# A change to a kernel

A Trainium2 kernel in raw Bass. Each change is traced through the code before it is run; then its result is given, and at the end why.

## The inputs

The reference program's inputs, by name, type and shape:

~~~text
x: float32 [8, 128, 128]
ctx_1024: float32 [8, 128, 128]
mask_BxSxS2_ik1: int32 [8, 128, 128]
L0_attn_w_q: float32 [16, 64, 128]
L0_attn_w_k: float32 [16, 64, 128]
L0_attn_w_v: float32 [16, 64, 128]
L0_attn_w_o: float32 [128, 1024]
L0_xattn_Wq: float32 [128, 128]
L0_xattn_bq: float32 [128]
L0_xattn_Wk: float32 [128, 128]
L0_xattn_bk: float32 [128]
L0_xattn_Wv: float32 [128, 128]
L0_xattn_bv: float32 [128]
L0_xattn_Wo: float32 [128, 128]
L0_xattn_bo: float32 [128]
L0_ffn_router_w: float32 [8, 128]
L0_ffn_w_gate: float32 [8, 256, 128]
L0_ffn_w_up: float32 [8, 256, 128]
L0_ffn_w_down: float32 [8, 128, 256]
~~~

## The kernel

This version passes the check below. Parts that the changes do not touch are left out, as marked.

~~~python
from contextlib import ExitStack
import concourse.bass as bass
from concourse import mybir
F32 = mybir.dt.float32
F32R = mybir.dt.float32r
BF16 = mybir.dt.bfloat16
I32 = mybir.dt.int32
ALU = mybir.AluOpType
ACT = mybir.ActivationFunctionType
AX_X = mybir.AxisListType.X
P = 128
EPS = 1e-5
# ... lines 13 to 16 left out
def spread(ap, axis, count):
    wide = ap.unsqueeze(axis)
    shape = list(wide.shape)
    shape[axis] = count
    return wide.broadcast_to(shape)
def build_decoder(nc, x, xT, ctxT, mask, wqT, wkT, wvT, woT, cwqT, cwkT, cwvT, cwoT, cbq, cbk, cbv, cbo,
                  parts, routerT, gateT, upT, down, out):
    B, S, D = x.shape
    H, DQ = 16, 64
    HC, DC = 16, 8
    E = routerT.shape[1]
    F = gateT.shape[1] // E
    NG = H // 4
    FB = F // P
    KB = E * FB
    CH = 256
    NCH = B * S // CH
    TB = CH // P
# ... lines 35 to 41 stand in the diff
    assert (S, D, H * DQ, HC * DC) == (P, P, 1024, D)
    with ExitStack() as ctx:
        def sb(name, shape, dt=F32):
            return ctx.enter_context(nc.sbuf_tensor(name, shape, dt))
        def sem(name):
            return ctx.enter_context(nc.semaphore(name))
        x_tok = sb("x_tok", [P, B, D])
        xT_all = sb("xT_all", [P, (B + 2) * S])
        ctxT_all = sb("ctxT_all", [P, (B + 2) * S])
        mask_add = sb("mask_add", [P, B, S], BF16)
        raw = sb("raw", [P, 2 * E * F])
        w_raw = raw[:, 0:3 * H * DQ].rearrange("p (a c) -> p a c", a=3)
        gu_raw = raw[:].rearrange("p (a c) -> p a c", a=2)
# ... lines 55 to 59 left out
        cwq_sb = sb("cwq_sb", [P, 4, P])
# ... lines 61 to 63 left out
        cbq_sb = sb("cbq_sb", [P, 4])
# ... lines 65 to 67 left out
        gu_hi = sb("gu_hi", [P, 2, E * F], F32R)
        gu_lo = sb("gu_lo", [P, 2, E * F], F32R)
        down_sb = sb("down_sb", [P, KB, D])
# ... lines 71 to 75 left out
        qkT = sb("qkT", [P, 2, H // 2, 2 * S])
        v_sb = sb("v_sb", [P, H, DQ + 1])
        nmax_s = sb("nmax_s", [P, H])
        masked_s = sb("masked_s", [P, 2, 4, S])
        probs_s = sb("probs_s", [P, 2, 4, S])
        probsT_s = sb("probsT_s", [P, 2, 4, S])
# ... lines 82 to 87 left out
        x1 = sb("x1", [P, D])
# ... lines 89 to 92 left out
        x1T = sb("x1T", [P, S])
# ... lines 94 to 97 left out
        q_f = sb("q_f", [P, 4, S])
# ... lines 99 to 105 left out
        probs_c = sb("probs_c", [P, 2, 4, S])
        probsT_c = sb("probsT_c", [P, 2, 4, S])
        rsum_c = sb("rsum_c", [P, HC])
        ccat = sb("ccat", [P, HC, DC])
        ccatT = sb("ccatT", [P, S])
        res2 = sb("res2", [P, D])
        stat2 = sb("stat2", [P, 6])
        mv2 = sb("mv2", [P, 4])
        x2_cur = sb("x2_cur", [P, D])
        x2T_cur = sb("x2T_cur", [P, S])
        x2_all = sb("x2_all", [P, B, D])
        x2T_hi = sb("x2T_hi", [P, B * S], F32R)
        x2T_lo = sb("x2T_lo", [P, B * S], F32R)
        logits = sb("logits", [P, B, E])
        r_m = sb("r_m", [P, 4, B])
        r_a = sb("r_a", [P, 6, B, E])
# ... lines 122 to 131 stand in the diff
        keep1, keep2, hot1, hot2, s2 = [
            free_s[:, 2 * TB * D + i * B * E:2 * TB * D + (i + 1) * B * E].rearrange("p (b e) -> p b e", b=B)
            for i in range(5)]
        stat3 = sb("stat3", [P, TB, 6])
        mv3 = sb("mv3", [P, TB, 4])
        bank = [ctx.enter_context(nc.psum_tensor(f"bank{i}", [P, 512], F32)) for i in range(8)]
# ... lines 138 to 148 stand in the diff
        stored = sem("stored")
        consts = sem("consts")
        mask_set = sem("mask_set")
# ... lines 152 to 154 left out
        gu_split = sem("gu_split")
# ... lines 156 to 160 left out
        maxed = {k: sem(f"maxed_{k}") for k in "sc"}
        exped = {k: sem(f"exped_{k}") for k in "sc"}
        turned = {k: sem(f"turned_{k}") for k in "sc"}
        turned_evac = {k: sem(f"turned_evac_{k}") for k in "sc"}
# ... lines 165 to 167 left out
             "ctx_ready ctx_copied mask_ready ck_proj cv_proj ck_evac cv_evac x1T_ps x1T_evac cq_proj cq_evac k_hi_done "
             "q_hi_done x1bo_done stack_k stack_q rec_c ccat_norm").split()]
        (ccatT_ps, ccatT_evac, wo_c, res2_done, stat2_done, aggr2_done, var2_done, pow2_done, x2_ready, x2T_ps,
# ... lines 171 to 180 stand in the diff
        def wait_apart(eng, *waits):
            waits = [(s, v if isinstance(v, int) else eng.snap(eng.to_reg(v), min_val=0)) for s, v in waits]
            eng.wait_ge(consts, 2)
            for s, v in waits:
                wait(eng, s, v)
        def slots(eng, slot):
            slot(0, 0, True, False, False)
            slot(1, 1, True, True, False)
            with eng.Fori(1, B // 2) as pair:
                slot(pair * 2, 0, True, True, True)
                slot(pair * 2 + 1, 1, True, True, True)
            slot(B, 0, False, True, True)
            slot(B + 1, 1, False, False, True)
        block = ctx.enter_context(nc.Block())
        @block.sync
        def _(sp):
# ... lines 197 to 206 left out
            sp.dma_start(cbrow[:, 0, :], cbv.rearrange("(a d) -> a d", a=1).broadcast_to([P, D])).then_inc(ld_cw, 16)
            sp.dma_start(cbrow[:, 1, :], cbo.rearrange("(a d) -> a d", a=1).broadcast_to([P, D])).then_inc(ld_cw, 16)
# ... lines 209 to 213 left out
            sp.dma_start(down_sb[:], down).then_inc(ld_down, 16)
            for c in range(NCH):
                for tb in range(TB):
                    b = c * TB + tb
                    sp.wait_ge(y_ready, b + 1)
                    sp.dma_start(out[b], y_out[:, tb, :]).then_inc(stored, 16)
            sp.wait_ge(stored, 16 * B)
        @block.gpsimd
        def _(pool):
# ... lines 223 to 239 left out
            for e in range(E):
                last = pool.memset(pos[:, :, e:e + 1], float(e - E))
# ... lines 242 to 257 left out
            def slot(n, odd, do_self, do_cross, do_post):
# ... lines 259 to 266 left out
                if do_self:
                    pool.wait_ge(ld_gu, 32)
                    raw = gu_raw[:, :, bass.ds(n * WP, WP)]
# ... lines 270 to 272 left out
                    pool.tensor_tensor(lo, raw, hi.bitcast(F32), ALU.subtract).then_inc(gu_split, 1)
# ... lines 274 to 279 left out
                if do_post:
                    wait_apart(pool, (x2_ready, l + 1))
# ... lines 282 to 284 left out
                    pool.tensor_copy(hi, x2T_cur[:]).then_inc(x2_split, 1)
                    wait_apart(pool, (x2_split, 2 * l + 1))
                    pool.tensor_tensor(lo, x2T_cur[:], hi.bitcast(F32), ALU.subtract).then_inc(x2_split, 1)
                if do_self:
                    wait_apart(pool, (maxed["c"], NG * n), (mask_set, 1))
# ... lines 290 to 294 left out
            for c in range(NCH):
                for tb in range(TB):
                    pool.wait_ge(var3_done, c * TB + tb + 1)
# ... lines 298 to 300 left out
        def _(act):
            act.dma_start(w_raw[:, 1, :], wkT).then_inc(ld_wk, 16)
            act.dma_start(ctxT_all[:, 0:B * S], ctxT).then_inc(ld_ctx, 16)
            act.dma_start(xT_all[:, 2 * S:B * S], xT[:, 2 * S:B * S]).then_inc(ld_xT_rest, 16)
            act.dma_start(mask_all, mask.rearrange("b q t -> q b t")).then_inc(ld_mask, 16)
            act.dma_start(x_tok[:], x.rearrange("b q d -> q b d")).then_inc(ld_x, 16)
            for i, cols in W_PARTS:
                act.wait_ge((ld_wq, ld_wk, ld_wv)[i], 16)
                act.activation(w_hi[:, i, cols], w_raw[:, i, cols], ACT.Copy, scale=W_SCALE[i]).then_inc(w_hi_done, 1)
            def exp(kind, g, n):
                masked, probs, nmax = (masked_s, probs_s, nmax_s) if kind == "s" else (masked_c, probs_c, nmax_c)
                act.wait_ge(maxed[kind], NG * n + g + 1)
                wait(act, turned[kind], NG * n + g - 1)
                for i in range(4):
# ... lines 315 to 320 stand in the diff
                    act.wait_ge(qk_proj, 4 * n + p + 1)
                    act.copy(qkT[:, :, p, :], (SA, SB_)[p % 2][:].rearrange("p (a c) -> p a c", a=2)).then_inc(qk_evac, 1)
                def evac_x1T():
                    act.wait_ge(x1T_ps, m + 1)
                    act.copy(x1T[:], TB_[:, 0:S]).then_inc(x1T_evac, 1)
                def round_q():
                    if do_cross:
                        act.wait_ge(cq_evac, m + 1)
                        wait(act, stack_q, m)
                        act.activation(q_hi[:], q_f[:], ACT.Copy, scale=part[:, 0:1]).then_inc(q_hi_done, 1)
# ... lines 331 to 337 stand in the diff
                        exp(*order[i])
                first = isinstance(n, int) and n == 0
                def evac_k(a):
                    wait(act, stack_k, n)
# ... lines 342 to 344 left out
                    for c in range(2):
                        s = 2 * a + c
                        last = act.activation(k_f[:, s, :], k_banks(first)[a][:, c * 2 * S:(c + 1) * 2 * S], ACT.Identity,
                                              bias=cb[:, 1, s:s + 1])
                    last.then_inc(ck_evac, 1)
                def round_k():
                    act.wait_ge(ck_evac, n + 2)
                    act.activation(k_hi[:], k_f[:], ACT.Copy, scale=part[:, 1:2]).then_inc(k_hi_done, 2)
                if do_self and not odd:
# ... lines 354 to 361 left out
                    if do_cross:
                        evac_x1T()
                    for p in range(4, 7):
                        evac_qk(p)
# ... lines 366 to 378 stand in the diff
                        act.wait_ge(ones_set, 1)
                    evac_v(0, OS)
                    at(1)
                    if odd:
                        round_q()
                    evac_v(1, TC)
# ... lines 385 to 387 left out
                if do_self and not odd:
                    round_k()
                for i in range(len(order) + 1):
                    if 2 <= i < len(order):
                        at(i)
                    if i and order[i - 1][0] == "c" and do_cross:
                        g = order[i - 1][1]
# ... lines 395 to 414 stand in the diff
            dve.memset(cv[:], 1.0).then_inc(ones_set, 1)
            dve.wait_ge(ones_set, 1)
            for done, (i, cols) in enumerate(W_PARTS):
                dve.wait_ge(w_hi_done, done + 1)
# ... lines 419 to 425 stand in the diff
                    waits.append((mask_ready, n + 1))
# ... lines 427 to 442 stand in the diff
                r = rsum_s[:, 4 * g:4 * g + 4]
                dve.reciprocal(r, o[:, :, DQ]).then_inc(rec_s, 1)
                dve.wait_ge(rec_s, NG * n + g + 1)
                dve.tensor_tensor(cat[:, g], o[:, :, 0:DQ], spread(r, 2, DQ),
                                  ALU.mult).then_inc(cat_norm, 1)
            def evac_catT(a, n):
                dve.wait_ge(catT_ps, 2 * n + a + 1)
                dve.tensor_copy(catT[:, 4 * a:4 * a + 4, :].rearrange("p c t -> p (c t)"), TC[:]).then_inc(catT_evac, 1)
            def statistics(res, stat, mv, sems, n):
                res_done, stat_done, aggr_done, var_done = sems
                dve.wait_ge(res_done, n + 1)
                dve.bn_stats(stat, res).then_inc(stat_done, 1)
                wait_apart(dve, (stat_done, n + 1))
# ... lines 456 to 468 stand in the diff
                    dve.scalar_tensor_tensor(out=q_stack[:], in0=q_f[:], scalar=part[:, 2:3], in1=q_hi[:].bitcast(F32),
                                             op0=ALU.mult, op1=ALU.add).then_inc(stack_q, 1)
                if odd:
                    at(0, group_max)
# ... lines 473 to 478 stand in the diff
                    dve.wait_ge(wo_c, l + 1)
# ... lines 480 to 490 stand in the diff
                    dve.wait_ge(ld_cw, 160)
                    wait(dve, mixed["c"], NG * m)
                    for a in range(2):
                        last = dve.tensor_tensor(cv[:, a * HC:(a + 1) * HC, 0:DC],
# ... lines 495 to 517 stand in the diff
                if do_self and not odd:
                    dve.wait_ge(k_hi_done, n + 2)
                    wait(dve, scored["c"], NG * n)
                    dve.scalar_tensor_tensor(out=k_stack[:], in0=k_f[:], scalar=part[:, 3:4], in1=k_hi[:].bitcast(F32),
                                             op0=ALU.mult, op1=ALU.add).then_inc(stack_k, 2)
                if do_self:
                    dve.wait_ge(wo_s, n + 1)
                    dve.wait_ge(ld_x, 16)
                    dve.tensor_tensor(res1[:], OS[:, 0:D], x_tok[:, bass.ds(n, 1), :].rearrange("p a d -> p (a d)"),
                                      ALU.add).then_inc(res1_done, 1)
                    statistics(res1[:], stat1[:], mv1, (res1_done, stat1_done, aggr1_done, var1_done), n)
                if do_cross:
                    o = OC[:, 0:HC * (DC + 1)].rearrange("p (h v) -> p h v", h=HC)
                    dve.wait_ge(mixed["c"], NG * m + NG)
                    dve.reciprocal(rsum_c[:], o[:, :, DC]).then_inc(rec_c, 1)
                    dve.wait_ge(rec_c, m + 1)
                    dve.tensor_tensor(ccat[:], o[:, :, 0:DC], spread(rsum_c[:], 2, DC),
                                      ALU.mult).then_inc(ccat_norm, 1)
                if do_self:
                    dve.wait_ge(pow1_done, n + 1)
                    wait(dve, x1T_ps, n)
                    wait(dve, x1bo_done, n)
                    dve.tensor_scalar(x1[:], res1[:], mv1[:, 0:1], mv1[:, 3:4], ALU.subtract,
                                      ALU.mult).then_inc(x1_ready, 1)
            slots(dve, slot)
            steps = [0]
# ... lines 544 to 549 stand in the diff
            d1, d2, t, u, e1, e2 = (r_a[:, i] for i in range(6))
            def wide(v):
                return spread(v, 2, E)
            tt = dve.tensor_tensor
            dve.wait_ge(logit_evac, B)
            def one_hot(dst, scores, top):
                step(tt(dst, scores, wide(top), ALU.is_equal))
                step(tt(dst, dst, pos[:], ALU.mult))
                step(dve.tensor_reduce(i1, dst, AX_X, ALU.min))
                step(tt(dst, pos[:], wide(i1), ALU.is_equal))
            def far(dst, diff, top):
                step(dve.scalar_tensor_tensor(out=dst, in0=s, scalar=-1.0, in1=s, op0=ALU.mult, op1=ALU.max))
                step(tt(dst, dst, wide(top), ALU.max))
# ... lines 563 to 569 left out
            step(dve.tensor_reduce(z1, s2[:], AX_X, ALU.max))
            step(tt(d2, s, wide(z1), ALU.subtract))
            far(keep2[:], d2, z1)
            step(tt(d2, s2[:], wide(z1), ALU.subtract))
            dve.engine_nop().then_inc(r_exp_in, 1)
            one_hot(hot2[:], s2[:], z1)
            dve.wait_ge(r_exp, 1)
            step(tt(e1, e1, keep1[:], ALU.mult))
            step(tt(e2, e2, keep2[:], ALU.mult))
            step(dve.tensor_reduce(z1, e1, AX_X, ALU.add))
            step(dve.tensor_reduce(z2, e2, AX_X, ALU.add))
            step(dve.reciprocal(z1, z1))
# ... lines 582 to 603 stand in the diff
            def statistics_of_y(c, tb):
                b = c * TB + tb
                dve.wait_ge(combined, (c * E + E - 1) * TB + tb + 1)
                dve.bn_stats(stat3[:, tb, :], acc[:, tb, :]).then_inc(stat3_done, 1)
                dve.wait_ge(stat3_done, b + 1)
                dve.bn_aggr(mv3[:, tb, 0:2], stat3[:, tb, :]).then_inc(aggr3_done, 1)
                dve.wait_ge(aggr3_done, b + 1)
                dve.tensor_scalar(mv3[:, tb, 2:3], mv3[:, tb, 1:2], EPS, None, ALU.add).then_inc(var3_done, 1)
            def normalise_y(c, tb):
                b = c * TB + tb
                dve.wait_ge(pow3_done, b + 1)
                wait(dve, stored, 16 * TB * c)
# ... lines 616 to 633 stand in the diff
                (wh, wl), (xh, xl) = w, xs
# ... lines 635 to 645 stand in the diff
                    rows, toks = slice(64 * (h % 2), 64 * (h % 2) + 64), slice(half * S, (half + 1) * S)
# ... lines 647 to 654 stand in the diff
                rows = slice(32 * j, 32 * j + 32)
                for i in range(4):
# ... lines 657 to 665 stand in the diff
                last.then_inc(turned[kind], 1)
            def mix_s(g, n):
                pe.wait_ge(turned_evac["s"], NG * n + g + 1)
                if g == 0:
                    pe.wait_ge(v_evac, 2 * n + 2)
                else:
                    pe.wait_ge(cat_norm, NG * n + g)
                for i, h in enumerate(GROUPS[g]):
                    last = pe.matmul(OS[:, i * (DQ + 1):(i + 1) * (DQ + 1)], probsT_s[:, g % 2, i, :], v_sb[:, h, :],
                                     start=True, stop=True)
                last.then_inc(mixed["s"], 1)
            def mix_c(j, m, half):
                pe.wait_ge(turned_evac["c"], NG * m + j + 1)
                for i in range(4):
                    h = 4 * j + i
                    last = pe.matmul(OC[:, h * (DC + 1):(h + WIDE) * (DC + 1)], probsT_c[:, j % 2, i, :],
                                     cv[:, half * HC + h:half * HC + h + WIDE, :].rearrange("p h v -> p (h v)"),
                                     start=True, stop=True)
                last.then_inc(mixed["c"], 1)
            def turn_cat(a, n):
                pe.wait_ge(cat_norm, NG * n + 2 * a + 2)
                for i in range(4):
                    g, half = 2 * a + i // 2, i % 2
                    last = pe.transpose(TC[:, i * P:(i + 1) * P],
                                        cat[:, g, 2 * half:2 * half + 2, :].rearrange("p h v -> p (h v)"), ident[:])
                last.then_inc(catT_ps, 1)
            def slot(n, odd, do_self, do_cross, do_post):
                m, l = n - 1, n - 2
                first = isinstance(n, int) and n == 0
                def project_qk(p):
# ... lines 696 to 704 left out
                    cols = slice(p * P, (p + 1) * P)
                    for a in range(2):
                        last = split_product(b[:, a * 2 * S:(a + 1) * 2 * S], (w_hi[:, a, cols], w_lo[:, a, cols]),
                                             (x_hi[:], x_lo[:]))
                    last.then_inc(qk_proj, 1)
                def project_v(c):
# ... lines 711 to 713 left out
                    if c == 0:
                        wait(pe, res1_done, n)
                    elif not odd and not first:
                        pe.wait_ge(ck_evac, n + 2)
                    cols, toks = slice(c * 512, (c + 1) * 512), slice(odd * S, (odd + 1) * S)
                    pe.matmul(b[:], x_hi[:, toks], w_hi[:, 2, cols], start=True, stop=False)
                    pe.matmul(b[:], x_hi[:, toks], w_lo[:, 2, cols], start=False, stop=False)
                    pe.matmul(b[:], x_lo[:, toks], w_hi[:, 2, cols], start=False, stop=True).then_inc(v_proj, 1)
                def turn_ccat():
                    pe.wait_ge(ccat_norm, l + 1)
                    pe.transpose(TB_[:, 0:S], ccat[:].rearrange("p h v -> p (h v)"), ident[:]).then_inc(ccatT_ps, 1)
                def project_out_c():
                    pe.wait_ge(ccatT_evac, l + 1)
                    pe.matmul(OC[:, 0:D], ccatT[:], cwo_sb[:], start=True, stop=True).then_inc(wo_c, 1)
                def turn_x1():
# ... lines 729 to 731 left out
                    pe.transpose(TB_[:, 0:S], x1[:], ident[:]).then_inc(x1T_ps, 1)
                def turn_x2():
                    pe.wait_ge(x2_ready, l + 1)
                    pe.transpose(OC[:, 0:S], x2_cur[:], ident[:]).then_inc(x2T_ps, 1)
                def project_kc(a):
# ... lines 737 to 740 left out
                    for c in range(2):
                        s = 2 * a + c
                        last = split_product(b[:, c * 2 * S:(c + 1) * 2 * S], (cwk_hi[:, s, :], cwk_lo[:, s, :]),
                                             (ctx_hi[:], ctx_lo[:]))
                    last.then_inc(ck_proj, 1)
                def project_vc():
                    pe.wait_ge(x1T_evac, m + 1)
                    pe.wait_ge(ctx_copied, m + 2)
                    for a in range(2):
                        last = pe.matmul(TB_[:, a * D:(a + 1) * D], ctx_cur[:, a * S:(a + 1) * S], cwv_sb[:], start=True,
                                         stop=True)
                    last.then_inc(cv_proj, 2)
                def project_qc():
                    pe.wait_ge(x1T_evac, m + 1)
# ... lines 755 to 771 stand in the diff
                        project_qk(1)
                        if not first:
# ... lines 774 to 793 stand in the diff
                        project_qk(7)
                    score(0)
                    score(1)
                    if do_self:
# ... lines 798 to 802 left out
                            pe.wait_ge(ck_evac, 2)
                else:
                    score(0)
# ... lines 806 to 815 stand in the diff
                        project_v(1)
                    if do_cross:
                        project_qc()
                        project_vc()
                for i in range(len(order) + 1):
                    score(i + 2)
                    if not do_cross and i < len(order) and live[order[i][0]]:
                        keep_warm(5)
                    if i < len(order) and live[order[i][0]]:
                        if i == 1 and do_cross:
                            pe.wait_ge(x1T_evac, m + 1)
                            if odd:
                                pe.wait_ge(cv_evac, m + 2)
                        if i == 2 and do_self:
# ... lines 830 to 836 stand in the diff
                            pe.wait_ge(logit_evac, l + 1)
                        if kind == "s":
                            mix_s(g, row)
                        else:
# ... lines 841 to 849 stand in the diff
                        pe.wait_ge(catT_evac, 2 * n + 2)
                        if first:
                            pe.wait_ge(ld_wo, 16)
                        for k in range(2 * NG):
                            last = pe.matmul(OS[:, 0:D], catT[:, k, :], wo_sb[:, k, :], start=(k == 0),
# ... lines 855 to 892 stand in the diff
    from concourse.bass_utils import run_bass_kernel_spmd
    a = {k: np.asarray(v) for k, v in inputs.items()}
    B, S, D = a["x"].shape
    w_o = a["L0_attn_w_o"]
    H, DQ, _ = a["L0_attn_w_q"].shape
    E, F, _ = a["L0_ffn_w_gate"].shape
    order = [h for group in head_order(H) for h in group]
    wo_rows = w_o.T.reshape(H, DQ, D)[order].reshape(H * DQ // P, P, D)
    down = a["L0_ffn_w_down"].transpose(0, 2, 1).reshape(E * F // P, P, D)
    row = np.arange(P)
    stack = 8 * (4 * (row // 32) + np.arange(4)[:, None]) + row % 8
    r = row % 32 // 8
# ... lines 905 to 936 left out
~~~

## The check

Each version is built for the chip and then run in the instruction-level simulator with its race detector on. The run must end, and the outputs must be finite and agree with the reference within bounds. A version can fail by a data race, a semaphore race, a deadlock, NaN or inf, wrong values, a read of memory that it has not written, or a refusal by the build. The simulator fills memory that was never written with NaN and refuses most reads of bytes that still belong to an earlier tile.

## Change 1, to the kernel above

~~~diff
--- before.py
+++ after.py
@@ -35,7 +35,16 @@
     WP = E * F // B
     GROUPS = head_order(H)
     ORDER = [("s", 0), ("s", 1), ("s", 2), ("c", 0), ("s", 3), ("c", 1), ("c", 2), ("c", 3)]
+    CROSS_ONLY = [("c", j) for j in range(4)]
     AT_X2, AT_LOGITS, AT_CAT, AT_OUT = 1, 2, (3, 6), 7
+    AT_X2_LAST, AT_LOGITS_LAST = 0, 0
+    FILL = {(B, "ccat"): [0], (B, "out"): [1], (B, "x1"): [2], (B, "q"): [3, 4], (B, 0): [5, 6], (B, 1): [7],
+            (B, 2): [8], (B, 3): [9], (B, 4): [10, 11], (B + 1, "ccat"): [12], (B + 1, "out"): [13, 14],
+            (B + 1, 0): [15]}
+    assert sum(FILL.values(), []) == list(range(KB))
+    def fill(n, place, work):
+        for k in FILL.get((n, place), ()) if isinstance(n, int) else ():
+            work(k)
     W_PARTS = [(0, slice(0, 512)), (1, slice(0, 512)), (0, slice(512, 1024)), (1, slice(512, 1024)), (2, slice(0, 1024))]
     W_SCALE = (DQ ** -0.5, 1.0, 1.0)
     WIDE = 10
@@ -122,10 +131,9 @@
         pos = sb("pos", [P, B, E])
         dense_w = sb("dense_w", [P, B, E])
         w_cur = sb("w_cur", [P, TB, E])
-        NS = 3
-        NH = 4
-        silu = probs_s[:].rearrange("p a h t -> p (a h t)")[:, 0:NS * CH].rearrange("p (a t) -> p a t", a=NS)
-        hid = masked_s[:].rearrange("p a h t -> p (a h t)").rearrange("p (a t) -> p a t", a=NH)
+        NS = 4
+        silu = probs_s[:].rearrange("p a h t -> p (a h t)").rearrange("p (a t) -> p a t", a=NS)
+        hid = [raw[:].rearrange("p (k t) -> p k t", k=KB), qkT[:].rearrange("p a k t -> p (a k) t")]
         free_s = probsT_s[:].rearrange("p a h t -> p (a h t)")
         acc = free_s[:, 0:TB * D].rearrange("p (a d) -> p a d", a=TB)
         y_out = free_s[:, TB * D:2 * TB * D].rearrange("p (a d) -> p a d", a=TB)
@@ -138,11 +146,13 @@
         SA, SB_, SC, TA, TB_, TC, OS, OC = bank
         SCORES = (SA, SB_, SC)
         TURNED = (TA, TB_, TC)
+        def q_bank(do_self):
+            return SC if do_self else SB_
         def k_banks(first):
             return (OC, SC) if first else (SC, TC)
-        PLACE = {group: i for i, group in enumerate(ORDER)}
-        GU_BANK = bank[0:4]
-        Y_BANK = [bank[4], bank[6]]
+        Y_BANK = [TA, TB_, OS]
+        def gu_bank(i):
+            return (OS, TC, SC)[i % 3] if i < KB else (SA, SB_, SC, TC)[i % 4]
         ld_xT, ld_xT_rest, ld_wq, ld_wk, ld_wv, ld_x, ld_ctx, ld_mask, ld_wo, ld_cw, ld_gu, ld_down = [
             sem(f"ld_{n}") for n in "xT xT_rest wq wk wv x ctx mask wo cw gu down".split()]
         cw_ready = sem("cw_ready")
@@ -171,10 +181,14 @@
          x2T_evac, logit_ps, logit_evac, x2_split) = [sem(n) for n in (
              "ccatT_ps ccatT_evac wo_c res2_done stat2_done aggr2_done var2_done pow2_done x2_ready x2T_ps "
              "x2T_evac logit_ps logit_evac x2_split").split()]
-        (r_step, r_exp_in, r_exp, dense_ready, w_cur_set, acc_set, gated, silued, hid_done, down_ps, combined, chained,
+        (r_step, r_exp_in, r_exp, dense_ready, w_cur_set, acc_set, gated, silued, gate_done, hid_done, down_ps, combined, chained,
          stat3_done, aggr3_done, var3_done, pow3_done, y_ready) = [sem(n) for n in (
-             "r_step r_exp_in r_exp dense_ready w_cur_set acc_set gated silued hid_done down_ps combined chained "
+             "r_step r_exp_in r_exp dense_ready w_cur_set acc_set gated silued gate_done hid_done down_ps combined chained "
              "stat3_done aggr3_done var3_done pow3_done y_ready").split()]
+        def groups(n, do_self):
+            return [(k, g, n if k == "s" else n - 1) for k, g in (ORDER if do_self else CROSS_ONLY)]
+        def banks(i, do_self):
+            return (SCORES[i % 3], TURNED[i % 3]) if do_self else (SCORES[i % 2], TURNED[i % 2])
         def wait(eng, s, value):
             if not isinstance(value, int) or value > 0:
                 eng.wait_ge(s, value)
@@ -315,6 +329,14 @@
                     last = act.activation(probs[:, g % 2, i, :], masked[:, g % 2, i, :], ACT.Exp, scale=-1.0,
                                           bias=nmax[:, 4 * g + i:4 * g + i + 1])
                 last.then_inc(exped[kind], 1)
+            def gate(i):
+                act.wait_ge(gated, i + 1)
+                wait(act, hid_done, i - NS + 1)
+                g = gu_bank(i)[:, 0:CH]
+                if i < KB:
+                    act.activation(silu[:, i % NS, :], g, ACT.Tanh, scale=0.5).then_inc(silued, 1)
+                else:
+                    act.activation(silu[:, i % NS, :], g, ACT.Silu).then_inc(silued, 1)
             def slot(n, odd, do_self, do_cross, do_post):
                 m, l = n - 1, n - 2
                 def evac_qk(p):
@@ -331,7 +353,7 @@
                 def evac_v(c, b):
                     act.wait_ge(v_proj, 2 * n + c + 1)
                     act.copy(v_sb[:, 8 * c:8 * c + 8, 0:DQ], b[:].rearrange("p (h v) -> p h v", v=DQ)).then_inc(v_evac, 1)
-                order = [(k, g, n if k == "s" else m) for k, g in ORDER]
+                order = groups(n, do_self)
                 live = {"s": do_self, "c": do_cross}
                 def at(i):
                     if live[order[i][0]]:
@@ -366,13 +388,23 @@
                     round_q()
                     evac_qk(7)
                     at(0)
-                elif do_cross:
+                elif do_cross and odd:
                     at(0)
                     evac_x1T()
-                    if not odd:
-                        round_q()
-                elif odd:
+                elif do_cross:
+                    fill(n, "ccat", gate)
+                    fill(n, "out", gate)
+                    evac_x1T()
+                    fill(n, "x1", gate)
+                    round_q()
+                    fill(n, "q", gate)
                     at(0)
+                    at(1)
+                elif do_self and odd:
+                    at(0)
+                if not do_cross and do_post:
+                    fill(n, "ccat", gate)
+                    fill(n, "out", gate)
                 if do_self:
                     wait(act, mixed["s"], NG * n)
                     if first:
@@ -395,20 +427,20 @@
                         act.wait_ge(turned["c"], NG * m + g + 1)
                         wait(act, mixed["c"], NG * m + g - 1)
                         act.copy(probsT_c[:, g % 2].rearrange("p h t -> p (h t)"),
-                                 TURNED[(i - 1) % 3][:]).then_inc(turned_evac["c"], 1)
-                    if i == AT_X2 + 1 and do_post:
+                                 banks(i - 1, do_self)[1][:]).then_inc(turned_evac["c"], 1)
+                    if i == (AT_X2 + 1 if do_self else AT_X2_LAST) and do_post:
                         act.wait_ge(x2T_ps, l + 1)
                         act.copy(x2T_cur[:], OC[:, 0:S]).then_inc(x2T_evac, 1)
+                    fill(n, i, gate)
             slots(act, slot)
-            act.wait_ge(r_exp_in, 1)
-            act.activation(r_a[:, 4:6].rearrange("p a b e -> p (a b e)"),
-                           r_a[:, 0:2].rearrange("p a b e -> p (a b e)"), ACT.Exp).then_inc(r_exp, 1)
-            for c in range(NCH):
-                for k in range(KB):
-                    i = c * KB + k
-                    act.wait_ge(gated, i + 1)
-                    wait(act, hid_done, i - NS + 1)
-                    act.activation(silu[:, i % NS, :], GU_BANK[i % 4][:, 0:CH], ACT.Silu).then_inc(silued, 1)
+            for i in range(KB, 2 * KB):
+                gate(i)
+                if i == KB + 11:
+                    act.wait_ge(r_exp_in, 1)
+                    act.activation(r_a[:, 4:6].rearrange("p a b e -> p (a b e)"),
+                                   r_a[:, 0:2].rearrange("p a b e -> p (a b e)"), ACT.Exp).then_inc(r_exp, 1)
+            for i in range(2 * KB, NCH * KB):
+                gate(i)
         @block.vector
         def _(dve):
             dve.memset(v_sb[:], 1.0)
@@ -419,7 +451,7 @@
                 dve.scalar_tensor_tensor(out=w_lo[:, i, cols], in0=w_raw[:, i, cols], scalar=W_SCALE[i],
                                          in1=w_hi[:, i, cols].bitcast(F32), op0=ALU.mult,
                                          op1=ALU.subtract).then_inc(w_lo_done, 1)
-            def group_max(kind, g, n):
+            def group_max(kind, g, n, b):
                 masked, nmax, add = (masked_s, nmax_s, causal) if kind == "s" else (masked_c, nmax_c, mask_cur)
                 waits = [(scored[kind], NG * n + g + 1), (exped[kind], NG * n + g - 1)]
                 if kind == "c" and g == 0:
@@ -427,16 +459,15 @@
                 wait_apart(dve, *waits)
                 for i in range(4):
                     last = dve.tensor_tensor_reduce(
-                        out=masked[:, g % 2, i, :], in0=SCORES[PLACE[kind, g] % 3][:, i * S:(i + 1) * S], in1=add[:], scale=-1.0,
+                        out=masked[:, g % 2, i, :], in0=b[:, i * S:(i + 1) * S], in1=add[:], scale=-1.0,
                         scalar=3e38, op0=ALU.add, op1=ALU.min, accum_out=nmax[:, 4 * g + i:4 * g + i + 1])
                 last.then_inc(maxed[kind], 1)
-            def evac_turned(kind, g, n):
+            def evac_turned(kind, g, n, b):
                 if kind == "c":
                     return
                 dve.wait_ge(turned["s"], NG * n + g + 1)
                 wait(dve, mixed["s"], NG * n + g - 1)
-                dve.tensor_copy(probsT_s[:, g % 2].rearrange("p h t -> p (h t)"), TURNED[PLACE[kind, g] % 3][:])\
-                    .then_inc(turned_evac["s"], 1)
+                dve.tensor_copy(probsT_s[:, g % 2].rearrange("p h t -> p (h t)"), b[:]).then_inc(turned_evac["s"], 1)
             def normalise_s(g, n):
                 o = OS[:, 0:4 * (DQ + 1)].rearrange("p (h v) -> p h v", h=4)
                 dve.wait_ge(mixed["s"], NG * n + g + 1)
@@ -456,13 +487,30 @@
                 dve.bn_aggr(mv[:, 0:2], stat).then_inc(aggr_done, 1)
                 dve.wait_ge(aggr_done, n + 1)
                 dve.tensor_scalar(mv[:, 2:3], mv[:, 1:2], EPS, None, ALU.add).then_inc(var_done, 1)
+            def hidden(i):
+                c, k = i // KB, i % KB
+                dve.wait_ge(silued, i + 1)
+                wait(dve, down_ps, (c - 2) * E + k // FB + 1 if c >= 2 else 0)
+                b, t = gu_bank(i), silu[:, i % NS, :]
+                if c == 0:
+                    dve.scalar_tensor_tensor(out=t, in0=t, scalar=1.0, in1=b[:, 0:CH], op0=ALU.add,
+                                             op1=ALU.mult).then_inc(gate_done, 1)
+                    dve.wait_ge(gate_done, i + 1)
+                    dve.scalar_tensor_tensor(out=hid[c % 2][:, k, :], in0=t, scalar=0.5, in1=b[:, CH:2 * CH],
+                                             op0=ALU.mult, op1=ALU.mult).then_inc(hid_done, 1)
+                else:
+                    dve.tensor_tensor(hid[c % 2][:, k, :], t, b[:, CH:2 * CH], ALU.mult).then_inc(hid_done, 1)
             def slot(n, odd, do_self, do_cross, do_post):
                 m, l = n - 1, n - 2
-                order = [(k, g, n if k == "s" else m) for k, g in ORDER]
+                order = groups(n, do_self)
                 live = {"s": do_self, "c": do_cross}
                 def at(i, f):
                     if 0 <= i < len(order) and live[order[i][0]]:
-                        f(*order[i])
+                        f(*order[i], banks(i, do_self)[f is evac_turned])
+                def normalise_x2():
+                    dve.wait_ge(pow2_done, l + 1)
+                    dve.tensor_scalar(x2_cur[:], res2[:], mv2[:, 0:1], mv2[:, 3:4], ALU.subtract,
+                                      ALU.mult).then_inc(x2_ready, 1)
                 def stack_of_q():
                     dve.wait_ge(q_hi_done, m + 1)
                     wait(dve, scored["c"], NG * m)
@@ -473,6 +521,7 @@
                 if do_post:
                     dve.wait_ge(ccatT_ps, l + 1)
                     dve.tensor_copy(ccatT[:], TB_[:, 0:S]).then_inc(ccatT_evac, 1)
+                    fill(n, "ccat", hidden)
                 if odd:
                     at(1, group_max)
                 if do_post:
@@ -480,11 +529,13 @@
                     dve.wait_ge(x1bo_done, l + 1)
                     dve.tensor_tensor(res2[:], OC[:, 0:D], x1bo[:], ALU.add).then_inc(res2_done, 1)
                     statistics(res2[:], stat2[:], mv2, (res2_done, stat2_done, aggr2_done, var2_done), l)
+                    fill(n, "out", hidden)
+                fill(n, "x1", hidden)
                 if do_cross:
                     if not do_post:
                         dve.wait_ge(cw_ready, 2)
                     dve.wait_ge(cq_proj, m + 1)
-                    dve.tensor_tensor(q_f[:], SC[:].rearrange("p (s t) -> p s t", s=4), spread(cbq_sb[:], 2, S),
+                    dve.tensor_tensor(q_f[:], q_bank(do_self)[:].rearrange("p (s t) -> p s t", s=4), spread(cbq_sb[:], 2, S),
                                       ALU.add).then_inc(cq_evac, 1)
                 if do_cross and odd:
                     dve.wait_ge(cv_proj, m + 2)
@@ -495,23 +546,28 @@
                                                  TB_[:, a * D:(a + 1) * D].rearrange("p (h v) -> p h v", v=DC),
                                                  cbrow[:, 0, :].rearrange("p (h v) -> p h v", v=DC), ALU.add)
                     last.then_inc(cv_evac, 2)
-                if not odd:
+                if do_self and not odd:
                     at(0, group_max)
                     at(1, group_max)
                 if do_cross:
                     stack_of_q()
+                if not do_self:
+                    normalise_x2()
+                fill(n, "q", hidden)
+                if not do_self:
+                    at(0, group_max)
+                    at(1, group_max)
                 for i in range(len(order) + 1):
                     at(i, evac_turned)
                     at(i + 2, group_max)
-                    if i == AT_X2 - 1 and do_post:
-                        dve.wait_ge(pow2_done, l + 1)
-                        dve.tensor_scalar(x2_cur[:], res2[:], mv2[:, 0:1], mv2[:, 3:4], ALU.subtract,
-                                          ALU.mult).then_inc(x2_ready, 1)
+                    if i == AT_X2 - 1 and do_post and do_self:
+                        normalise_x2()
                     if i >= 1 and order[i - 1][0] == "s" and do_self:
                         normalise_s(order[i - 1][1], n)
                     if i in AT_CAT and do_self:
                         evac_catT(AT_CAT.index(i), n)
-                    if i == AT_LOGITS and do_post:
+                    fill(n, i, hidden)
+                    if i == (AT_LOGITS if do_self else AT_LOGITS_LAST) and do_post:
                         dve.wait_ge(logit_ps, l + 1)
                         dve.tensor_copy(logits[:, bass.ds(l, 1), :].rearrange("p a e -> p (a e)"),
                                         OC[:, 0:E]).then_inc(logit_evac, 1)
@@ -544,6 +600,9 @@
             def step(ins):
                 steps[0] += 1
                 ins.then_inc(r_step, 1)
+                two, third = (steps[0] - 1) // 3, (steps[0] - 1) % 3
+                if third < 2 and 2 * two + third < KB:
+                    hidden(KB + 2 * two + third)
                 dve.wait_ge(r_step, steps[0])
             s = logits[:]
             m1, i1, z1, z2 = (r_m[:, i, :] for i in range(4))
@@ -582,22 +641,19 @@
             step(dve.reciprocal(z2, z2))
             step(tt(hot1[:], hot1[:], wide(z1), ALU.mult))
             step(tt(hot2[:], hot2[:], wide(z2), ALU.mult))
-            step(tt(dense_w[:], hot1[:], hot2[:], ALU.add))
-            def hidden(i):
-                dve.wait_ge(silued, i + 1)
-                wait(dve, down_ps, (i // FB) - NH // FB + 1)
-                dve.tensor_tensor(hid[:, i % NH, :], silu[:, i % NS, :], GU_BANK[i % 4][:, CH:2 * CH],
-                                  ALU.mult).then_inc(hid_done, 1)
+            tt(dense_w[:], hot1[:], hot2[:], ALU.add).then_inc(dense_ready, 1)
             def combine(c, e):
                 ce = c * E + e
                 dve.wait_ge(down_ps, ce + 1)
+                if ce == 0:
+                    dve.wait_ge(dense_ready, 1)
                 for tb in range(TB):
                     b = c * TB + tb
                     if e == 0:
                         wait(dve, y_ready, b - TB + 1)
                     else:
                         dve.wait_ge(combined, (ce - 1) * TB + tb + 1)
-                    dve.scalar_tensor_tensor(out=acc[:, tb, :], in0=Y_BANK[ce % 2][:, tb * P:(tb + 1) * P],
+                    dve.scalar_tensor_tensor(out=acc[:, tb, :], in0=Y_BANK[ce % 3][:, tb * P:(tb + 1) * P],
                                              scalar=dense_w[:, b, e:e + 1],
                                              in1=x2_all[:, b, :] if e == 0 else acc[:, tb, :],
                                              op0=ALU.mult, op1=ALU.add).then_inc(combined, 1)
@@ -616,18 +672,21 @@
                 dve.tensor_scalar(y_out[:, tb, :], acc[:, tb, :], mv3[:, tb, 0:1], mv3[:, tb, 3:4],
                                   ALU.subtract, ALU.mult).then_inc(y_ready, 1)
             for c in range(NCH + 1):
-                for i in range(KB if c < NCH else TB + 2):
-                    if c < NCH:
-                        hidden(c * KB + i)
-                    if c and i == 1:
-                        combine(c - 1, E - 1)
-                    if c and 2 <= i < 2 + TB:
-                        statistics_of_y(c - 1, i - 2)
-                    if c and i == 1 + TB:
+                for e in range(E if c < NCH else 3):
+                    if c + e:
+                        if e == 0:
+                            combine(c - 1, E - 1)
+                        elif c < NCH:
+                            combine(c, e - 1)
+                    if c + 2 < NCH:
+                        for fb in range(FB):
+                            hidden((c + 2) * KB + e * FB + fb)
+                    if c and e == 1:
+                        for tb in range(TB):
+                            statistics_of_y(c - 1, tb)
+                    if c and e == 2:
                         for tb in range(TB):
                             normalise_y(c - 1, tb)
-                    if c < NCH and i % FB == FB - 1 and i > FB:
-                        combine(c, i // FB - 1)
         @block.tensor
         def _(pe):
             def split_product(dst, w, xs, start=True):
@@ -635,11 +694,24 @@
                 pe.matmul(dst, wh, xh, start=start, stop=False)
                 pe.matmul(dst, wh, xl, start=False, stop=False)
                 return pe.matmul(dst, wl, xh, start=False, stop=True)
+            def gate_up(i):
+                c, k = i // KB, i % KB
+                b = gu_bank(i)
+                if k == 0:
+                    pe.wait_ge(x2_split, 2 * TB * (c + 1))
+                    if c == 0:
+                        pe.wait_ge(gu_split, 2 * B)
+                wait(pe, hid_done, i - 2 if i < KB else i - 3)
+                toks = slice(c * CH, (c + 1) * CH)
+                cols = slice(k * P, (k + 1) * P)
+                for a in range(2):
+                    last = split_product(b[:, a * CH:(a + 1) * CH], (gu_hi[:, a, cols], gu_lo[:, a, cols]),
+                                         (x2T_hi[:, toks], x2T_lo[:, toks]))
+                last.then_inc(gated, 1)
             def keep_warm(times):
                 for _ in range(times):
                     pe.matmul(OC[:], x_hi[:, 0:S], w_hi[:, 2, 0:512], start=True, stop=True)
-            def score_s(g, n, half):
-                b = SCORES[PLACE["s", g] % 3]
+            def score_s(g, n, half, b):
                 if not half and g < 2:
                     pe.wait_ge(qk_evac, 4 * n + 7 + g)
                 for i, h in enumerate(GROUPS[g]):
@@ -647,8 +719,7 @@
                     last = pe.matmul(b[:, i * S:(i + 1) * S], qkT[rows, 0, h // 2, toks], qkT[rows, 1, h // 2, toks],
                                      start=True, stop=True)
                 last.then_inc(scored["s"], 1)
-            def score_c(j, m, half):
-                b = SCORES[PLACE["c", j] % 3]
+            def score_c(j, m, half, b):
                 if j == 0:
                     pe.wait_ge(stack_q, m + 1)
                     pe.wait_ge(stack_k, m + 2 - half)
@@ -657,9 +728,8 @@
                     last = pe.matmul(b[:, i * S:(i + 1) * S], q_stack[rows, i, :],
                                      k_stack[rows, i, half * S:(half + 1) * S], start=True, stop=True)
                 last.then_inc(scored["c"], 1)
-            def turn(kind, g, n):
+            def turn(kind, g, n, b):
                 probs = probs_s if kind == "s" else probs_c
-                b = TURNED[PLACE[kind, g] % 3]
                 pe.wait_ge(exped[kind], NG * n + g + 1)
                 for i in range(4):
                     last = pe.transpose(b[:, i * S:(i + 1) * S], probs[:, g % 2, i, :], ident[:])
@@ -755,17 +825,20 @@
                     if do_self and not odd:
                         pe.wait_ge(ck_evac, n + 1)
                     for s in range(4):
-                        last = pe.matmul(SC[:, s * S:(s + 1) * S], cwq_sb[:, s, :], x1T[:], start=True, stop=True)
+                        last = pe.matmul(q_bank(do_self)[:, s * S:(s + 1) * S], cwq_sb[:, s, :], x1T[:], start=True, stop=True)
                     last.then_inc(cq_proj, 1)
-                order = [(k, g, n if k == "s" else m) for k, g in ORDER]
+                order = groups(n, do_self)
                 live = {"s": do_self, "c": do_cross}
                 def score(i):
                     if i < len(order):
                         kind, g, row = order[i]
-                        if i == 2 and do_cross:
+                        if i == (2 if do_self else 1) and do_cross:
                             pe.wait_ge(cq_evac, m + 1)
+                        if do_cross and not do_self and i >= 2:
+                            pe.wait_ge(maxed["c"], NG * m + i - 1)
                         if live[kind]:
-                            (score_s if kind == "s" else score_c)(g, row, odd if kind == "s" else 1 - odd)
+                            (score_s if kind == "s" else score_c)(g, row, odd if kind == "s" else 1 - odd,
+                                                                  banks(i, do_self)[0])
                 if not odd:
                     if do_self:
                         project_qk(0)
@@ -774,20 +847,24 @@
                             project_kc(0)
                     if do_post:
                         turn_ccat()
+                        fill(n, "ccat", gate_up)
                     if do_self:
                         project_qk(2)
                         if not first:
                             project_kc(1)
                     if do_post:
                         project_out_c()
+                        fill(n, "out", gate_up)
                     if do_self:
                         project_qk(3)
                     if do_cross:
                         turn_x1()
+                        fill(n, "x1", gate_up)
                     if do_self:
                         project_qk(4)
                     if do_cross:
                         project_qc()
+                        fill(n, "q", gate_up)
                     if do_self:
                         project_qk(5)
                         project_qk(6)
@@ -806,10 +883,12 @@
                     score(1)
                     if do_post:
                         turn_ccat()
+                        fill(n, "ccat", gate_up)
                     if do_self:
                         project_v(0)
                     if do_post:
                         project_out_c()
+                        fill(n, "out", gate_up)
                     if do_cross:
                         turn_x1()
                     if do_self:
@@ -830,7 +909,7 @@
                             pe.wait_ge(v_evac, 2 * n + 2)
                         if i == 5 and do_self:
                             pe.wait_ge(catT_evac, 2 * n + 1)
-                        turn(*order[i])
+                        turn(*order[i], banks(i, do_self)[1])
                     if i >= 1 and live[order[i - 1][0]]:
                         kind, g, row = order[i - 1]
                         if (kind, g) == ("c", 0) and do_post:
@@ -841,9 +920,10 @@
                             mix_c(g, row, 1 - odd)
                     if i in AT_CAT and do_self:
                         turn_cat(AT_CAT.index(i), n)
-                    if i == AT_X2 and do_post:
+                    if i == (AT_X2 if do_self else AT_X2_LAST) and do_post:
                         turn_x2()
-                    if i == AT_LOGITS and do_post:
+                    fill(n, i, gate_up)
+                    if i == (AT_LOGITS if do_self else AT_LOGITS_LAST) and do_post:
                         pe.wait_ge(x2T_evac, l + 1)
                         pe.matmul(OC[:, 0:E], x2T_cur[:], router_sb[:], start=True, stop=True).then_inc(logit_ps, 1)
                     if i == AT_OUT and do_self:
@@ -855,38 +935,25 @@
                                              stop=(k == 2 * NG - 1))
                         last.then_inc(wo_s, 1)
             slots(pe, slot)
-            def gate_up(c, k):
-                i = c * KB + k
-                b = GU_BANK[i % 4]
-                wait(pe, hid_done, i - 3)
-                toks = slice(c * CH, (c + 1) * CH)
-                cols = slice(k * P, (k + 1) * P)
-                for a in range(2):
-                    last = split_product(b[:, a * CH:(a + 1) * CH], (gu_hi[:, a, cols], gu_lo[:, a, cols]),
-                                         (x2T_hi[:, toks], x2T_lo[:, toks]))
-                last.then_inc(gated, 1)
             def down_product(c, e):
                 ce = c * E + e
                 pe.wait_ge(hid_done, (ce + 1) * FB)
-                wait(pe, combined, TB * (ce - 1))
+                wait(pe, combined, TB * (ce - 2))
                 for tb in range(TB):
                     for fb in range(FB):
-                        i = ce * FB + fb
-                        last = pe.matmul(Y_BANK[ce % 2][:, tb * P:(tb + 1) * P],
-                                         hid[:, i % NH, tb * P:(tb + 1) * P], down_sb[:, e * FB + fb, :],
+                        last = pe.matmul(Y_BANK[ce % 3][:, tb * P:(tb + 1) * P],
+                                         hid[c % 2][:, e * FB + fb, tb * P:(tb + 1) * P], down_sb[:, e * FB + fb, :],
                                          start=(fb == 0), stop=(fb == FB - 1))
                 last.then_inc(down_ps, 1)
-            pe.wait_ge(x2_split, 2 * B)
-            pe.wait_ge(gu_split, 2 * B)
+            for i in range(KB, 2 * KB):
+                gate_up(i)
             pe.wait_ge(ld_down, 16)
-            pe.wait_ge(exped["c"], NG * B)
             for c in range(NCH):
                 for e in range(E):
-                    for fb in range(FB):
-                        gate_up(c, e * FB + fb)
-                    if c or e:
-                        down_product(*((c, e - 1) if e else (c - 1, E - 1)))
-            down_product(NCH - 1, E - 1)
+                    down_product(c, e)
+                    if c + 2 < NCH:
+                        for fb in range(FB):
+                            gate_up((c + 2) * KB + e * FB + fb)
 def kernel(**inputs):
     import numpy as np
     import concourse.bacc as bacc
~~~

### Trace

1. Diff, hunk by hunk.
- Constants: CROSS_ONLY, AT_X2_LAST, AT_LOGITS_LAST, FILL (its 16 entries fix KB = 16), `fill`.
- Buffers: silu becomes 4 slots in probs_s; hid becomes `[raw, qkT]`, 16 slots of 256 each.
- Banks: `q_bank`, Y_BANK = TA, TB_, OS; `gu_bank` uses OS/TC/SC below KB and SA/SB_/SC/TC after.
- Semaphores: gate_done added; `groups` and `banks` helpers, modulo 2 in slots without self work.
- ACT: `gate(i)`, Tanh below KB; fills in slots B and B+1; router Exp placed after gate(KB+11).
- DVE: `hidden(i)`, bank arguments, `normalise_x2`, fills, hidden inside `step`, dense_ready, new combine/statistics/normalise loop.
- PE: `gate_up(i)`, bank arguments, cq in SB_, fills, new tail of down products.

2. Sizes. raw holds 2*E*F = 4096 values = 16 x 256. qkT is 2*8*256 = 16 x 256. probs_s is 1024 = 4 x 256. All views fit exactly, and no large buffer is added.

3. Does hidden(0) overwrite raw while Pool still splits from it? `gate_up(0)` waits `gu_split, 2 * B`, and hidden(0) follows through gated and silued. It also waits x2_split 4, which is blocks 0 and 1, two increments each. Closed. qkT is first overwritten by hidden(16), behind gated 17, which PE raises after its last score_s; the Trainium skill (tensor engine) says matmuls complete in program order. Closed.

4. Bank reuse for i < 16. gate_up(3) takes OS again and waits hid_done 1, which is hidden(0). The first OS write follows turn_ccat's wait on ccat_norm B-1, which DVE issues after its wait on res1_done for row B-1. TC in slot B-1 ends with catT_evac, on which PE waits. SC's last scores were read before exped, and PE waited for that before turning. At the change of rings, gate_up(18) takes SC after hid_done 15 (hidden(14) used SC), and gate_up(19) takes TC after 16 (hidden(13) used TC). Closed.

5. Slot B, order of the queues. PE: ccat, gate 0, out, gate 1, x1, gate 2, q, gates 3 and 4, score 0, score 1. ACT: 0, 1, evac_x1T, 2, round_q, 3, 4, exp 0, exp 1. DVE: 0, 1, 2, cq_evac, stack_q, x2, 3, 4, group_max 0 and 1. gate_up(4) needs hid_done 2, already raised. score(2) needs maxed 4m+1, raised before the loop. At loop trip 0 gate_up(5) and (6) need 3 and 4, and logits follow x2T_evac. Trip 1 has mix_c(0) after logit_evac, and gate_up(7) needs 5. Trip 4 has gate_up(10) and (11), needing 8 and 9, raised by trip 3. No cycle.

6. With two turned banks, does turn(c2) overwrite TA before ACT copies c0? PE issued mix_c(0) in trip 1 behind `turned_evac["c"]` 4m+1, and turn(c2) comes in trip 2. Closed. Score bank SA for j = 2 has the new wait on maxed. SB_ for j = 1 waits cq_evac.

7. Slot B+1. gates 12, then 13 and 14, then 15 need hid_done 10, 11, 12 and 13. DVE runs hidden(12) after ccatT, (13) and (14) after res2, and (15) before the logit copy. The queues agree, and `normalise_x2()` is called once because do_self is false.

8. Arithmetic of c = 0. t = tanh(g/2), then (t+1)*g, then times 0.5 and up: silu(g)*up. The in-place result is guarded by gate_done. Each instruction has one PSUM tensor input. ACT rewrites a silu slot at i after hid_done i-3, so hidden(i-4) is finished. Closed.

9. Router section. Steps 1 and 2 issue hidden(16) and (17), steps 4 and 5 issue 18 and 19, step 23 issues 31. ACT wants r_exp_in after gate(27). gate(27) needs hid_done 24, thus hidden(23), which is step 11. Some router lines between are left out, so the step number at r_exp_in cannot be counted exactly; a cycle would need hidden(28) or later (step 19) before the nop, or hidden(23) missing before `dve.wait_ge(r_exp, 1)`. Nothing printed shows either.

10. PE tail. down_product(ce) uses bank ce%3 and waits combined TB*(ce-2), so ce-3 has been read. hid[c%2] is rewritten by hidden for c+2 only after down_ps c*E+e+1. PE issues down_product(c, e) before gate_up of the same e, so this closes.

11. DVE tail by hand, with TB = 2. Trip c=0, e=0: no combine, hidden for c=2 if it exists. c=0, e=1: combine(0,0); its y_ready values are -1 and 0, so `wait` drops them. c=0 goes on to combine(0, E-2). Trip c=1, e=0: combine(0, E-1). Trip c=1, e=1: `elif c < NCH: combine(c, e - 1)` runs combine(1, 0) first. There tb = 0, b = 2, and `wait(dve, y_ready, b - TB + 1)` waits for y_ready >= 1.

12. Who raises y_ready to 1? The printed increment is the last line of normalise_y, on DVE: `.then_inc(y_ready, 1)`. normalise_y(0, 0) is called under `if c and e == 2`, one trip later on the same queue. statistics_of_y(0, .) is also later, after the combine within trip e = 1. Could another engine do it? sync only waits on y_ready, and Pool's tail is keyed on var3_done, which DVE has not raised either. normalise_y needs statistics in any case.

13. Is c = 1 a real chunk? ACT and PE run i from KB to 2*KB, which is chunk 1, and xT is loaded from 2*S to B*S as a separate rest, so B > 2. B is even by the slot pairs, so NCH >= 2. The old loop at i = 3 with FB = 2 placed normalise_y(c-1) before combine(c, 0); the new one reverses them.

14. Consequence beyond the hang: even without that wait, combine(1, 0) would overwrite acc before its statistics. The wait prevents this and blocks instead. PE and ACT run a little ahead and stop on combined or hid_done; sync stays on y_ready 1.

15. Weighing. Slots, banks and aliased buffers close. The self-wait of DVE at combine(1, 0) is met on every schedule, before any output is stored. The forecast is a hang.

Verdict before the run: it deadlocks (chance of passing: 3 in 100).

### Result

The version deadlocked.

~~~text
DeadlockException: Deadlock detected!
simulate(): machine quiescent with 50 timeline(s) still parked — deadlock:
  core 0 I-1971: parked on SemWait { wait: SyncWait { sync_type: semaphore, id: 197, ant_name: Some("y_ready"), wait_mode: sem_ge_imm, wait_value: Some(1), wait_reg: None }, receive_overhead_ns: 7 }
  core 0 I-3555: parked on SemWait { wait: SyncWait { sync_type: semaphore, id: 191, ant_name: Some("combined"), wait_mode: sem_ge_imm, wait_value: Some(18), wait_reg: None }, receive_overhead_ns: 29 }
~~~

## Trying a fix

Steps 11 and 12 found it: the `y_ready` 1 park is DVE in `combine(1, 0)`, queued before `normalise_y(0, 0)`. The other park, `combined` 18, is PE's `down_product` at `ce` 11. Statistics and normalisation of chunk c-1 must precede `combine(c, 0)`; dropping the wait would overwrite `acc`.

~~~diff
--- before.py
+++ after.py
@@ -673,5 +673,8 @@
                                   ALU.subtract, ALU.mult).then_inc(y_ready, 1)
             for c in range(NCH + 1):
-                for e in range(E if c < NCH else 3):
+                for e in range(E if c < NCH else 2):
+                    if c and e == 1:
+                        for tb in range(TB):
+                            normalise_y(c - 1, tb)
                     if c + e:
                         if e == 0:
@@ -682,10 +685,7 @@
                         for fb in range(FB):
                             hidden((c + 2) * KB + e * FB + fb)
-                    if c and e == 1:
+                    if c and e == 0:
                         for tb in range(TB):
                             statistics_of_y(c - 1, tb)
-                    if c and e == 2:
-                        for tb in range(TB):
-                            normalise_y(c - 1, tb)
         @block.tensor
         def _(pe):
~~~

DVE now runs `combine(c - 1, E - 1)`, its hidden blocks, the statistics, `normalise_y`, then `combine(c, 0)`, so `y_ready` rises first. `down_product(c, 0)` needs only `combined` TB*(c*E-2), already raised, so the hidden blocks before the statistics can finish. The last trip needs two rounds. No buffer or count changes. The risk is a race or value fault in later chunks that the deadlock hid; the rings and aliases checked in the trace make that less likely. Chance of passing: 85 in 100.

The patched version passed the check.

The run confirms the order: every wait in the tail is met. It was not run on a chip. The patch cures the fault, giving up `combine(c, 0)`, `combine(c, 1)` and the hidden blocks of rounds 1 and 2 ahead of `normalise_y`. The message names no engine for `y_ready` 1; sync's first wait has that value too. "must precede" holds for one `acc`; a second copy could also do. "needs only `combined`" omits `hid_done`, already raised.

## Why change 1 failed

A semaphore wait can be met only by an increment that does not itself stand behind that wait. Here both stood on one in-order queue. The rule comes from the code; before the change the normalisation was issued ahead of the next chunk's first accumulate, which protected these lines. A chip would hang too (not run): the Trainium skill's page on debugging hangs lists unsatisfiable semaphore waits as a cause.

The trace in hindsight. Steps 11 and 12 decided it, and the cause is the real one.

Step 14 is false for ACT: "PE and ACT run a little ahead and stop on combined or hid_done". With E = 8 and NCH of at least 4, PE issues gates up to 53 before it parks on `combined`. `gate(53)` needs hid_done 50, which hidden(49) has raised, so ACT stops in gate(54) on `gated` 55. With NCH of 2 or 3 ACT has finished.

Step 9 left the router's order open on left-out lines. The wait for 18 lies beyond chunk 0's combines, so the router did not block. Step 14's overwrite of `acc` before its statistics is a real second dependence; the patched version meets it by running the statistics in round `e = 0`, ahead of the next chunk's first combine.

To carry over. When the instructions of a queue are reordered, compare each wait's value with the increments that can be reached without passing that wait, whether they stand on the same queue or on another that depends on it. Where the wait guards a buffer that is reused, keep the old uses ahead of the new write, or give the buffer a second copy.
